# A change to a kernel

A Trainium2 kernel in raw Bass. Each change is traced through the code before it is run; then its result is given, and at the end why.

## The inputs

From the reference program:

~~~python
kernel_name = 'mk_perceiver_d2_seqx_r8_9fe096'
~~~

The reference program's inputs, by name, type and shape:

~~~text
x: float32 [32, 64, 512]
ctx_4096: float32 [32, 128, 512]
L0_xattn_Wq: float32 [1536, 512]
L0_xattn_Wk: float32 [384, 512]
L0_xattn_Wv: float32 [384, 512]
L0_xattn_Wo: float32 [512, 1536]
L0_attn_Wq: float32 [512, 512]
L0_attn_bq: float32 [512]
L0_attn_Wk: float32 [512, 512]
L0_attn_bk: float32 [512]
L0_attn_Wv: float32 [512, 512]
L0_attn_bv: float32 [512]
L0_attn_Wo: float32 [512, 512]
L0_attn_bo: float32 [512]
L0_ffn_gate_w: float32 [512, 8]
L0_ffn_up_w: float32 [512, 1024]
L0_ffn_down_w: float32 [1024, 512]
L0_ffn_fc1_w: float32 [512, 256]
L0_ffn_fc2_w: float32 [256, 512]
L0_ffn_expert_w: float32 [256, 256]
L0_ffn_ln_gamma: float32 [512]
L0_ffn_ln_beta: float32 [512]
L1_xattn_Wq: float32 [512, 4096]
L1_xattn_Wk: float32 [512, 512]
L1_xattn_Wv: float32 [512, 512]
L1_xattn_Wo: float32 [4096, 512]
L1_attn_Wq: float32 [512, 512]
L1_attn_Wk: float32 [512, 128]
L1_attn_Wv: float32 [512, 128]
L1_attn_Wo: float32 [512, 512]
L1_ffn_W: float32 [512, 512]
L1_ffn_b: float32 [512]
~~~

## The kernel

This version passes the check below. Parts that the changes do not touch are left out, as marked.

~~~python
from contextlib import ExitStack
import numpy as np
import concourse.bass as bass
from concourse import mybir
F32 = mybir.dt.float32
BF16 = mybir.dt.bfloat16
ALU = mybir.AluOpType
ACT = mybir.ActivationFunctionType
AX = mybir.AxisListType
P = 128
B, L, D = 32, 64, 512
S = 128
KC = D // P
NT = B * L // P
GB = 4
# ... lines 16 to 20 left out
HI, LO = 0, 1
# ... lines 22 to 24 left out
class Cross:
    def __init__(self, name, heads, hd):
# ... lines 27 to 31 left out
        self.fills = [("q", n) for n in range(self.nh // 2)] + [("kc", 0), ("kl", 0), ("vc", 0), ("vl", 0)]
        self.nf = len(self.fills)
        self.nqk = self.nf - 2
# ... lines 35 to 42 left out
class Self:
    def __init__(self, name, rope):
        self.name, self.rope = name, rope
        self.kvc = 1 if rope else KC
        if rope:
            self.fills = [("q", 0), ("r", 0), ("q", 1), ("r", 1), ("k", 0), ("r", 2), ("v", 0), ("v", 1)]
            self.chunks = [("wq", 0, KC), ("wk", 0, KC), ("wv", 0, KC), ("wo", 0, KC)]
        else:
            self.fills = [("q", 0), ("q", 1), ("k", 0), ("k", 1), ("v", 0), ("v", 1)]
            self.chunks = [("wq", 0, KC), ("wk", 0, KC), ("wv", 0, KC), ("wo", 0, KC), ("bv", 0, 1), ("bo", 0, 1)]
        self.nf = len(self.fills)
        self.nrope = 3 if rope else 0
class Ffn:
    name = "L0_ffn"
    hidden, lat, experts = 1024, 256, 8
    fills = [("f", 0), ("u", 0), ("u", 1), ("u", 2), ("u", 3), ("e", 0), ("g", 0), ("g", 1)]
    nf = len(fills)
# ... lines 60 to 66 left out
UNITS = 2 * GB
QX = 4
# ... lines 69 to 72 left out
def build(nc, a, out, layers=6):
    ctx = ExitStack()
    with ctx:
# ... lines 76 to 179 left out
        names = ("ident_set ident_ok const_ok x_out credits scratch_in "
                 "ln_stat ln_mv ln_var ln_rstd ln_xn "
                 "w_hi w_free ctx_hi ctx_ok "
                 "proj_full proj_hi proj_free s_full s_free nmax nbias_ok exp_ok rinv_ok p_ok "
# ... lines 184 to 188 left out
        sm = {n: sem(n) for n in names}
# ... lines 190 to 199 left out
        def block_of(kind, c, **raised):
            plan.append((kind, dict(done), c))
            for n, k in raised.items():
                done[n] += k
        for n in range(layers):
            if n < 5:
                c = (X0, A0, F0, X1, A1)[n]
                block_of("prep", c, ln_stat=1, ln_mv=1, ln_var=1, ln_rstd=1, ln_xn=NT, proj_full=NT, proj_hi=NT,
                         proj_free=NT, w_hi=len(c.chunks), w_free=len(c.chunks))
            if n in (0, 3):
                c = X0 if n == 0 else X1
                f, j, t = KV * NG * c.nf, KV * B, KV * NT
                block_of("cross", c, proj_full=f, proj_hi=f, proj_free=f, s_full=j * c.sbanks, nmax=j,
# ... lines 213 to 215 left out
            if n in (1, 4):
                c = A0 if n == 1 else A1
                f, j = NG * c.nf, NG * UNITS
                block_of("self", c, proj_full=f, proj_hi=f, proj_free=f, s_full=j, nmax=j, summed=j, shifted=j,
                         qlo_ok=NT * QX, qlo2_ok=NT * QX, exp_ok=j, rinv_ok=j, p_ok=j, t_full=j, t_hi=j, t_free=j,
                         pv_full=NT, pv_hi=NT, pv_free=NT, o_full=NT, o_free=NT, xg=NG, qm_ok=NT * QX, vx_ok=NT * 2,
                         rope_ok=NG * c.nrope, rot_ok=NG * c.nrope, rope_lo=NG * c.nrope, zero_ok=1)
            if n == 2:
                c = F0
                f = NG * c.nf
                block_of("ffn0", c, proj_full=f, proj_hi=f, proj_free=f, h_hi=NG * 4, h_ok=NG * 4, gate_ok=NT,
# ... lines 227 to 258 left out
        def w_split_lo(dve, t0w, c, n, h):
            dve.wait_ge(sm["w_hi"], t0w + h * len(c.chunks) + (n + 1))
            hi, stage = chunk_dst(c, HI, n)
            lo, _ = chunk_dst(c, LO, n)
# ... lines 263 to 271 left out
                kind, n = fill
                hd = c.hd
                if kind == "q":
                    return (ps[0:hd, :].rearrange("p (h b t) -> p h b t", h=2, b=GB),
                            q_view(c, par, part)[:, :, 2 * n:2 * n + 2, :].rearrange("p b h t -> p h b t"))
                if kind == "kc":
                    return ps[0:hd, :].rearrange("p (b t) -> p b t", b=GB), kT[0:hd, par, part, :, 0:S]
                if kind == "kl":
                    return (ps[0:hd, 0:GB * L].rearrange("p (b t) -> p b t", b=GB),
                            kT[0:hd, par, part, :, S:KEYS])
                if kind == "vc":
                    return (ps[:, 0:GB * hd].rearrange("p (b t) -> p b t", b=GB), v_view(c, par, part)[:, 0:GB, :])
                return (ps[:, 0:GT * hd].rearrange("p (b t) -> p b t", b=GT),
                        v_view(c, par, part)[:, GB:GB + GT, :])
            return views
        def cross_order(c, fill, ctx, seam):
            order, fills = [], iter(range(c.nf) if fill else ())
            def take(k):
                for n in (n for _, n in zip(range(k), fills)):
                    order.append(("fill", n, 1))
            if c.nf == 8:
                before, after = ([1, 1, 2, 0], [1, 1, 0, 1]) if not seam else ([0, 0, 1, 3], [0, 1, 1, 1])
            else:
                before, after = ([1, 0, 1, 0], [1, 1, 0, 1]) if not seam else ([0, 0, 1, 1], [0, 1, 1, 1])
            weights = iter(c.proj_w if seam else ())
            for b in range(GB):
                if ctx:
                    order.append(("ctx", b, 2))
                if seam and b < 2:
                    order += [("w", n, 1) for _, n in zip(range((len(c.proj_w) + 1 - b) // 2), weights)]
                take(before[b])
                if b < GB - 1:
                    order.append(("scores", b + 1, 0))
                elif fill:
                    order.append(("scores", 0, 1))
                order.append(("turn", b, 0))
                if b < GB - 1:
                    order += [("exp", b + 1, 0), ("norm", b + 1, 0)]
                elif fill:
                    order += [("exp", 0, 1), ("norm", 0, 1)]
                if b == 2:
                    order.append(("out", 0, 0))
                take(after[b])
                order.append(("pv", b, 0))
            take(c.nf)
            order.append(("out", 1, 0))
            if seam:
                order += [("w", n, 1) for n in c.out_w]
            return order
        def cross_walk(c, eng, step):
            def run(what, n, ahead, U, par, h, g, seam=False):
                if what == "w":
                    step(what, n, None, None, h + 1, None)
                elif ahead and seam:
                    step(what, n, U + ahead, (par + ahead) % 2, h + 1, 0)
                else:
                    step(what, n, U + ahead, (par + ahead) % 2, h, g)
            for k in range(KC):
                step("ctx", k, 0, 0, 0, 0)
            for n in range(c.nf):
                step("fill", n, 0, 0, 0, 0)
            for k in range(KC):
                step("ctx", k, 1, 1, 0, 1)
            for what in ("scores", "exp", "norm"):
                step(what, 0, 0, 0, 0, 0)
            def head(h, last):
                with eng.Fori(0, NG // 2 - 1) as i:
                    for par in (0, 1):
                        for what, n, ahead in cross_order(c, True, True, False):
                            run(what, n, ahead, h * NG + i * 2 + par, par, h, i * 2 + par)
                for par in (0, 1):
                    for what, n, ahead in cross_order(c, par == 0 or not last, not last, par == 1 and not last):
                        run(what, n, ahead, h * NG + (NG - 2 + par), par, h, NG - 2 + par, par == 1)
            with eng.Fori(0, KV - 1) as h:
                head(h, False)
            head(KV - 1, True)
        def swdst(c, part, name, i, n):
            m = D if name in ("wq", "wo", "bv", "bo") else c.kvc * P
            return sw[name][:, part, i:i + n, 0:m], P, m
        def fwdst(c, part, name, i, n):
# ... lines 352 to 362 stand in the diff
                if not (last and ahead):
                    order.append((what, n, ahead))
            for u in range(UNITS + 1):
                if u:
                    put("pv", u - 1)
                if u in (UNITS // 2, UNITS):
# ... lines 369 to 382 stand in the diff
        def ffn_order(c, last):
            order = [("fill", n, 1) for n in range(4) if not last] + [("down", 0, 0)]
            return order + [("fill", n, 1) for n in range(4, 8) if not last] + [("down", 1, 0)]
        def walk(eng, first, order, c, step):
            for what, n in first:
                step(what, n, 0, 0)
            with eng.Fori(0, NG // 2 - 1) as i:
                for par in (0, 1):
                    for what, n, ahead in order(c, False):
                        step(what, n, i * 2 + (par + ahead), (par + ahead) % 2)
            for par in (0, 1):
                for what, n, ahead in order(c, par == 1):
# ... lines 395 to 404 stand in the diff
            return sk[:, par, part, 0:1, :] if m == 2 else sq[:, par, part, 2 * m:2 * m + 2, :]
        def spread(eng, t0, c, n, U, par, part):
            tile, piece = divmod(n, QX)
            nq = 4 if c.rope else 2
            eng.wait_ge(sm["proj_free"], 2 + t0["proj_full"] + U * c.nf + nq)
            if c.rope:
                eng.wait_ge(sm["rope_lo"], t0["rope_lo"] + U * c.nrope + 2)
            if tile == 1:
                eng.wait_ge(sm["s_full"], t0["s_full"] + U * UNITS)
            elif not (isinstance(U, int) and U == 0):
                eng.wait_ge(sm["s_full"], t0["s_full"] + U * UNITS - UNITS // 2)
            for h in range(piece * HPC // QX, (piece + 1) * HPC // QX):
                if part == LO and (h % 2 == 0) != (eng is nc.scalar):
                    continue
                src = sq[:, par, part, :, tile * P:(tile + 1) * P].rearrange("p c (b t) -> p c b t", b=2)
                if part == HI:
                    e = eng.tensor_scalar(qm[:, tile, part, :, :, h, :], src, hmask[:, h:h + 1], None, ALU.mult)
                elif eng is nc.gpsimd:
                    e = eng.tensor_tensor(qm[:, tile, part, :, :, h, :], src,
                                          hmask[:, h:h + 1].unsqueeze(2).unsqueeze(3).to_broadcast([P, KC, 2, L]), ALU.mult)
                else:
                    e = eng.activation(qm[:, tile, part, :, :, h, :], src, ACT.Copy, scale=hmask[:, h:h + 1])
            return e
        def unit(u):
            b, half = divmod(u, 2)
            return b, b // 2, b % 2, 2 * half
        def xtile(t):
            return X[:, bass.ds(t, 1), :].rearrange("p o d -> p (o d)")
        def carry(eng, col):
            if eng is nc.gpsimd:
                eng.tensor_tensor(carrier[:, col:col + 1], neghalf[:, 0:1], neghalf[:, 0:1], ALU.mult)
            else:
                eng.memset(carrier[:, col:col + 1], 0.0)
        block = ctx.enter_context(nc.Block())
        @block.sync
        def _(sp):
            for n in sm:
                if n not in once:
                    sp.sem_inc(sm[n], START)
            for slot in range(XT):
                sp.sem_inc(xt_out[slot], 16)
            for n in range(NT // PREP_T):
                sp.dma_start(X[:, n * PREP_T:(n + 1) * PREP_T, :],
                             a["x"].rearrange("(t p) d -> p t d", p=P)[:, n * PREP_T:(n + 1) * PREP_T, :]).then_inc(x_in[n], 16)
            sp.dma_start(consts[:, :], a["consts"]).then_inc(sm["bias_in"], 16)
            sp.dma_start(bqk[:, :, :], a["L0_attn_bqk"]).then_inc(sm["bias_in"], 16)
            def chunk_in(t0, c, n, h=0):
                name, i, k = c.chunks[n]
                nm = c.name
                if isinstance(c, Cross):
                    w = c.nh * c.hd if name == "wq" else c.hd
                    if name == "wo":
                        src = a[nm + "_Wo"].rearrange("(v h p) m -> v p h m", p=c.hd, h=c.nh)[bass.ds(h, 1), :, i:i + k, :].rearrange("o p h m -> (o p) h m")
                    else:
                        src = a[nm + "_W" + name[1]].rearrange("(k p) m -> p k m", p=P)[:, i:i + k, bass.ds(h * w, w)]
                elif isinstance(c, Ffn):
                    src = a[nm + "_" + name + "_w"].rearrange("(k p) m -> p k m", p=P)[:, i:i + k, :]
                elif name in ("bv", "bo"):
                    src = a[nm + "_" + name].rearrange("(o k m) -> o k m", o=1, k=1).to_broadcast([P, 1, D])
                else:
                    src = a[nm + "_W" + name[1]].rearrange("(k p) m -> p k m", p=P)[:, i:i + k, :]
                sp.wait_ge(sm["w_free"], t0["w_hi"] + h * len(c.chunks) + (n + 1))
                _, stage = chunk_dst(c, HI, n)
                sp.dma_start(stage, src).then_inc(w_in[n % 2], 16)
            def prep(t0, c):
                nw, sent = len(c.chunks), 2
                for n in (0, 1):
                    chunk_in(t0, c, n)
                split = 0
                for what, f in prep_order(c):
                    if what == "w":
                        split += 1
                    elif what == "tile":
                        while sent < min(split + 2, nw):
                            chunk_in(t0, c, sent)
                            sent += 1
                        sp.wait_ge(sm["proj_free"], 2 + t0["proj_full"] + f + 1)
                        sp.dma_start(scratch[f].rearrange("p s k t -> p (s k t)"),
                                     xt[:, f % XT].rearrange("p s k t -> p (s k t)")).then_inc(xt_out[f % XT], 16)
                for n in range(sent, nw):
# ... lines 485 to 488 left out
            def cross(t0, c):
# ... lines 490 to 497 left out
                def group_in(U, par, gi):
                    sp.wait_ge(sm["ctx_ok"], t0["ctx_ok"] + (U - 1) * KC)
                    ctx_load(U, par, gi)
                    sp.wait_ge(sm["proj_full"], t0["proj_full"] + (U - 1) * c.nf)
# ... lines 502 to 523 left out
            def groups_in(t0, c):
                scratch_whole(t0)
                with sp.Fori(0, NG // 2) as i:
                    for par in (0, 1):
                        sp.wait_ge(sm["proj_full"], t0["proj_full"] - c.nf + (i * 2 + par) * c.nf)
# ... lines 529 to 564 left out
        def _(pool):
# ... lines 566 to 580 left out
            def cross(t0, c):
                def step(what, n, U, par, h, g):
# ... lines 583 to 586 left out
                    elif what == "scores":
# ... lines 588 to 599 left out
            def self_(t0, c):
# ... lines 601 to 603 left out
                def step(what, n, U, par):
                    if what == "fill" and c.fills[n][0] == "r":
                        m = c.fills[n][1]
# ... lines 607 to 610 left out
                        pool.wait_ge(sm["proj_hi"], t0["proj_full"] + U * c.nf + (n + 1))
                        hi, lo = (rope_dst(m, par, x) for x in (HI, LO))
                        pool.tensor_tensor(lo, rt1[:, 0:w].rearrange("p (c t) -> p c t", t=GT * P), hi, ALU.subtract).then_inc(sm["rope_lo"], 1)
                    if what == "qx":
                        spread(pool, t0, c, n, U, par, LO).then_inc(sm["qlo2_ok"], 1)
                    if what == "sum":
                        Q, s = t0["exp_ok"] + U * UNITS + n, n % SCB
# ... lines 618 to 620 left out
            def ffn0(t0, c):
                pool.wait_ge(sm["gb_in"], 32)
                def step(what, n, U, par):
                    if what == "fill" and c.fills[n][0] == "u":
                        m = c.fills[n][1]
# ... lines 626 to 657 left out
        def _(act):
# ... lines 659 to 668 left out
            def cross(t0, c):
                def step(what, n, U, par, h, g):
# ... lines 671 to 680 left out
                    if what == "fill":
                        src, dst = fill_io(c, c.fills[n], par, HI)(proj_ps[n % 2])
                        act.wait_ge(sm["proj_full"], t0["proj_full"] + U * c.nf + (n + 1))
# ... lines 684 to 691 left out
                    elif what == "turn":
# ... lines 693 to 703 left out
            def self_(t0, c):
                act.wait_ge(sm["zero_ok"], t0["zero_ok"] + 1)
                act.wait_ge(sm["bias_in"], 32)
                def step(what, n, U, par):
                    if what == "fill":
                        kind, m = c.fills[n]
                        ps = proj_ps[n % 2]
                        F = t0["proj_full"] + U * c.nf + (n + 1)
                        if kind in "qk" and not c.rope:
# ... lines 713 to 730 left out
                    elif what == "qx":
                        spread(act, t0, c, n, U, par, LO).then_inc(sm["qlo_ok"], 1)
                    elif what == "vx":
                        act.wait_ge(sm["proj_free"], 2 + t0["proj_full"] + U * c.nf + c.nf)
# ... lines 735 to 747 left out
                    elif what == "scores":
                        act.wait_ge(sm["shifted"], t0["shifted"] + U * UNITS + (n + 1))
                        act.activation(sc[:, n % SCB], sc[:, n % SCB], ACT.Exp, scale=HD ** -0.5).then_inc(sm["exp_ok"], 1)
                    elif what == "turn":
                        act.wait_ge(sm["t_full"], t0["t_full"] + U * UNITS + (n + 1))
# ... lines 753 to 757 left out
            def ffn0(t0, c):
                def step(what, n, U, par):
                    if what == "fill":
                        kind, m = c.fills[n]
                        ps = proj_ps[n % 2]
                        F = t0["proj_full"] + U * c.nf + (n + 1)
                        act.wait_ge(sm["proj_full"], F)
                        two = ps[:, :].rearrange("p (c t) -> p c t", c=2)
                        if kind == "u":
                            act.activation(relu32, ps[:, :], ACT.Relu).then_inc(sm["proj_hi"], 1)
                            act.wait_ge(sm["proj_free"], 2 + F)
# ... lines 769 to 807 left out
        def _(dve):
            dve.memset(credit[:, 0:1], 0.0).then_inc(sm["proj_free"], 2)
# ... lines 810 to 818 left out
            def prep(t0, c):
                x_final(t0)
                for what, f in prep_order(c):
# ... lines 822 to 840 left out
                    else:
                        dve.wait_ge(sm["proj_hi"], t0["proj_full"] + f + 1)
                        dve.tensor_tensor(xt[:, f % XT, LO], bank[f % 2][:, :].rearrange("p (k t) -> p k t", k=KC),
                                          xt[:, f % XT, HI], ALU.subtract).then_inc(sm["proj_free"], 1)
            def cross(t0, c):
                def step(what, n, U, par, h, g):
# ... lines 847 to 852 left out
                    if what == "fill":
                        src, lo = fill_io(c, c.fills[n], par, LO)(proj_ps[n % 2])
                        _, hi = fill_io(c, c.fills[n], par, HI)(proj_ps[n % 2])
                        dve.wait_ge(sm["proj_hi"], t0["proj_full"] + U * c.nf + (n + 1))
                        dve.tensor_tensor(lo, src, hi, ALU.subtract).then_inc(sm["proj_free"], 1)
                    elif what == "scores":
# ... lines 859 to 867 left out
                    elif what == "turn":
# ... lines 869 to 885 left out
            def self_(t0, c):
                dve.wait_ge(sm["bias_in"], 32)
                def step(what, n, U, par):
                    if what == "fill":
                        kind, m = c.fills[n]
                        ps = proj_ps[n % 2]
                        F = t0["proj_full"] + U * c.nf + (n + 1)
                        if kind in "qk" and not c.rope:
# ... lines 894 to 900 left out
                            e.then_inc(sm["proj_free"], 1)
                        elif kind in "qk":
# ... lines 903 to 906 left out
                            dve.tensor_tensor(rt1[:, 0:g * L].rearrange("p (g t) -> p g t", g=g), ps[:, 0:g * L].rearrange("p (g t) -> p g t", g=g),
                                              cos.unsqueeze(1).to_broadcast([P, g, L]), ALU.mult).then_inc(sm["proj_free"], 1)
                        elif kind == "r":
                            g = GB * (1 if m == 2 else 2)
                            dve.wait_ge(sm["proj_full"], F)
                            dve.tensor_tensor(rt2[:, 0:g * L].rearrange("p (g t) -> p g t", g=g), ps[:, 0:g * L].rearrange("p (g t) -> p g t", g=g),
                                              sin.unsqueeze(1).to_broadcast([P, g, L]), ALU.mult).then_inc(sm["proj_free"], 1)
                            dve.wait_ge(sm["proj_free"], 2 + F)
                            dve.memset(credit[:, 7:8], 0.0).then_inc(sm["rot_ok"], 1)
                        else:
                            dve.wait_ge(sm["proj_hi"], F)
                            dve.tensor_tensor(sv[:, LO, m, 0:c.kvc * P], ps[:, 0:c.kvc * P], sv[:, HI, m, 0:c.kvc * P],
                                              ALU.subtract).then_inc(sm["proj_free"], 1)
                    elif what == "qx":
                        spread(dve, t0, c, n, U, par, HI).then_inc(sm["qm_ok"], 1)
                    elif what == "scores":
                        Q, s = t0["exp_ok"] + U * UNITS + n, n % SCB
                        dve.wait_ge(sm["s_full"], t0["s_full"] + U * UNITS + (n + 1))
                        rows = score_ps[n % 2][:, :].rearrange("p (g k) -> p g k", g=HPC)
                        dve.tensor_reduce(smax[:, s], rows, AX.X, ALU.max, negate=True).then_inc(sm["nmax"], 1)
                        dve.wait_ge(sm["nmax"], t0["nmax"] + U * UNITS + (n + 1))
                        dve.tensor_tensor(sc[:, s], rows, smax[:, s].unsqueeze(2).to_broadcast([P, HPC, L]), ALU.add).then_inc(sm["shifted"], 1)
                    elif what == "sum":
                        Q, s = t0["exp_ok"] + U * UNITS + n, n % SCB
                        dve.wait_ge(sm["exp_ok"], Q + 1)
                        dve.tensor_reduce(ssum[:, s], sc[:, s], AX.X, ALU.add).then_inc(sm["summed"], 1)
                        dve.wait_ge(sm["summed"], t0["summed"] + U * UNITS + (n + 1))
                        dve.reciprocal(sinv[:, s], ssum[:, s]).then_inc(sm["rinv_ok"], 1)
                    elif what == "turn":
                        dve.wait_ge(sm["t_hi"], t0["t_hi"] + U * UNITS + (n + 1))
# ... lines 937 to 945 left out
            def ffn0(t0, c):
                def step(what, n, U, par):
                    if what == "fill":
                        kind, m = c.fills[n]
                        ps = proj_ps[n % 2]
                        F = t0["proj_full"] + U * c.nf + (n + 1)
                        dve.wait_ge(sm["proj_hi"], F)
                        two = ps[:, :].rearrange("p (c t) -> p c t", c=2)
                        if kind == "u":
                            dve.wait_ge(sm["h_ok"], t0["h_ok"] + U * 4 + m)
                            dve.scalar_tensor_tensor(out=sq32, in0=ps[:, :], scalar=0.0, in1=relu32,
                                                     op0=ALU.max, op1=ALU.mult).then_inc(sm["proj_free"], 1)
                        elif kind == "f":
                            dve.tensor_tensor(fT[:, LO], two, fT[:, HI], ALU.subtract).then_inc(sm["proj_free"], 1)
                        elif kind == "e":
                            dve.tensor_tensor(eT[:, par, LO], two, eT[:, par, HI], ALU.subtract).then_inc(sm["proj_free"], 1)
                        else:
                            carry(dve, 1)
                            dve.max(top8[:, m], logits[:, m]).then_inc(sm["proj_free"], 1)
                            dve.wait_ge(sm["proj_free"], 2 + F)
# ... lines 966 to 1061 left out
        def _(pe):
# ... lines 1063 to 1075 left out
            def prep(t0, c):
                for f in range(NT):
                    pe.wait_ge(sm["ln_xn"], t0["ln_xn"] + f + 1)
                    pe.wait_ge(sm["proj_free"], t0["proj_full"] + f + 1)
# ... lines 1080 to 1082 left out
            def cross(t0, c):
# ... lines 1084 to 1086 left out
                def step(what, n, U, par, h, g):
# ... lines 1088 to 1090 left out
                    if what == "fill":
                        kind, m = c.fills[n]
                        ps = proj_ps[n % 2]
                        pe.wait_ge(sm["proj_free"], t0["proj_full"] + U * c.nf + (n + 1))
# ... lines 1095 to 1119 left out
                        else:
                            for t in range(GT):
                                for k in range(KC):
                                    mm = product(ps[:, t * hd:(t + 1) * hd], lambda s: xg[:, par, t, s, k, :],
                                                 lambda s: w(wv, s, k, 0, hd), k == 0, k == KC - 1)
                        mm.then_inc(sm["proj_full"], 1)
                    elif what == "scores":
                        if n == 0:
                            pe.wait_ge(sm["proj_free"], 2 + t0["proj_full"] + U * c.nf + c.nqk)
                        pe.wait_ge(sm["exp_ok"], J)
                        for j in range(c.pairs):
                            mm = product(score_ps[j // 2][:, (j % 2) * KEYS:(j % 2 + 1) * KEYS],
                                         lambda s: q_view(c, par, s)[:, n, 2 * j:2 * j + 2, :].rearrange("p h t -> p (h t)"),
                                         lambda s: kT[0:hd, par, s, n, :], True, True)
                            if j % 2 == 1:
                                mm.then_inc(sm["s_full"], 1)
                    elif what == "turn":
                        pe.wait_ge(sm["p_ok"], J + 1)
                        pe.wait_ge(sm["t_free"], J + 1)
                        c0 = S if n % 2 == 0 else L
                        w_ = L if n % 2 == 0 else P
                        for j in range(c.pairs):
                            pe.transpose(turn_ps[0][:, j * P:(j + 1) * P], probs[:, n % 2, j, 0:S], identf[:, :])
                            mm = pe.transpose(turn_ps[1][0:w_, j * P:(j + 1) * P], probs[:, n % 2, j, c0:c0 + w_], identf[:, :])
                        mm.then_inc(sm["t_full"], 1)
                    elif what == "pv":
                        pe.wait_ge(sm["t_free"], J + 2)
                        if n == 0:
                            pe.wait_ge(sm["proj_free"], 2 + t0["proj_full"] + U * c.nf + c.nf)
                        pe.wait_ge(sm["pv_free"], t0["pv_free"] + U * GB + (n + 1))
                        m = c.nh * L
                        product(pv_ps[0:hd, 0:m], lambda s: v_view(c, par, s)[:, n, :], lambda s: pT1[:, s, 0:m], True, False)
                        product(pv_ps[0:hd, 0:m], lambda s: v_view(c, par, s)[:, GB + n // 2, :],
                                lambda s: pT2[:, n % 2, s, 0:m], False, True).then_inc(sm["pv_full"], 1)
                    elif what == "out":
                        pe.wait_ge(sm["pv_free"], U * GB + t0["pv_free"] + (2 * n + 3))
                        pe.wait_ge(sm["o_free"], t0["o_free"] + U * GT + (n + 1))
                        if n == 0:
                            pe.wait_ge(sm["w_free"], 2 + t0["w_hi"] + h * c.nw)
                        for q_ in range(c.nh):
                            mm = product(out_ps[:, :], lambda s: att[0:hd, s, q_ * P:(q_ + 1) * P],
                                         lambda s: wo[0:hd, s, q_ * D:(q_ + 1) * D], q_ == 0, q_ == c.nh - 1)
                        mm.then_inc(sm["o_full"], 1)
                pe_start(t0)
                cross_walk(c, pe, step)
            def self_(t0, c):
                pe_start(t0)
                pe.wait_ge(sm["w_free"], 2 + t0["w_hi"])
                kw = c.kvc * P
                def step(what, n, U, par):
                    if what == "fill":
                        kind, m = c.fills[n]
                        ps = proj_ps[n % 2]
                        pe.wait_ge(sm["proj_free"], t0["proj_free"] + U * c.nf + (n + 1))
                        if n == 0:
                            pe.wait_ge(xg_in[par], 8 * GT * t0["xg"] + (U - par) * (8 * GT) + 16 * GT)
                        if kind in "qk":
                            w = sw["wq" if kind == "q" else "wk"]
                            for j in range(1 if kind == "k" and c.rope else 2):
                                ch = 2 * m + j
                                for k in range(KC):
                                    mm = product(ps[:, j * GT * P:(j + 1) * GT * P], lambda s: w[:, s, k, ch * P:(ch + 1) * P],
                                                 lambda s: xg[:, par, :, s, k, :], k == 0, k == KC - 1)
                        elif kind == "r":
                            wd = GT * P * (1 if m == 2 else 2)
                            pe.wait_ge(sm["proj_hi"], t0["proj_hi"] + U * c.nf + n)
                            mm = pe.matmul(ps[:, 0:wd], perm, raw32[:, 0:wd], start=True, stop=True)
                        else:
                            for k in range(KC):
                                mm = product(ps[:, 0:kw], lambda s: xg[:, par, m, s, k, :], lambda s: sw["wv"][:, s, k, 0:kw],
                                             k == 0, k == KC - 1 and c.rope)
                            if not c.rope:
                                for s in (HI, LO):
                                    mm = pe.matmul(ps[:, :], row0[:, :], sw["bv"][:, s, 0, :], start=False, stop=s == LO,
                                                   skip_group_check=True)
                        mm.then_inc(sm["proj_full"], 1)
                    elif what == "scores":
                        _, tile, bt, c0 = unit(n)
                        pe.wait_ge(sm["shifted"], t0["shifted"] + U * UNITS + n - 1)
                        if n % 4 == 0:
                            pe.wait_ge(sm["qm_ok"], t0["qm_ok"] + U * (GT * QX) + (tile + 1) * QX)
                            pe.wait_ge(sm["qlo_ok"], t0["qlo_ok"] + U * (GT * QX) + (tile + 1) * QX)
                            pe.wait_ge(sm["qlo2_ok"], t0["qlo2_ok"] + U * (GT * QX) + (tile + 1) * QX)
                            pe.wait_ge(sm["proj_free"], 2 + t0["proj_free"] + U * c.nf + c.nf)
                            if c.rope:
                                pe.wait_ge(sm["rope_lo"], t0["rope_lo"] + U * c.nrope + c.nrope)
                        tok = (tile * 2 + bt) * L
                        pe.matmul(score_ps[n % 2][:, :], identb[:, :], maskb[:, :].unsqueeze(1).to_broadcast([P, HPC, L]), start=True, stop=False, skip_group_check=True)
                        for ci in range(2):
                            for t in range(2):
                                for j in range(2):
                                    at = ((ci * 2 + t) * 2 + j) * L
                                    kc = 0 if c.rope else c0 + ci
                                    mm = product(score_ps[n % 2][:, at:at + L],
                                                 lambda s: qm[:, tile, s, c0 + ci, bt, 4 * j + 2 * t:4 * j + 2 * t + 2, :].rearrange("p h t -> p (h t)"),
                                                 lambda s: sk[:, par, s, kc, tok:tok + L], False, True)
                        mm.then_inc(sm["s_full"], 1)
                    elif what == "turn":
                        pe.wait_ge(sm["p_ok"], t0["p_ok"] + U * UNITS + (n + 1))
                        pe.wait_ge(sm["t_free"], t0["t_free"] + U * UNITS + n)
                        for g in range(4):
                            mm = pe.transpose(turn_ps[n % 2][:, g * P:(g + 1) * P],
                                              sc[:, n % SCB, 2 * g:2 * g + 2, :].rearrange("p g k -> p (g k)"), identf[:, :])
                        mm.then_inc(sm["t_full"], 1)
                    elif what == "pv":
                        _, tile, bt, c0 = unit(n)
                        pe.wait_ge(sm["t_free"], 2 + t0["t_free"] + U * UNITS + n)
                        if n % 4 == 0:
                            pe.wait_ge(sm["vx_ok"], t0["vx_ok"] + U * (GT * 2) + (tile + 1) * 2)
                            pe.wait_ge(sm["pv_free"], t0["pv_free"] + U * GT + (tile + 1))
                        for ci in range(2):
                            at = (c0 + ci) * P + bt * L
                            for th in range(4):
                                kc = 0 if c.rope else c0 + ci
                                col = (ci * 4 + th) * L
                                mm = product(pv_ps[:, at:at + L], lambda s: vx[:, tile, s, bt, kc, th, :],
                                             lambda s: spT[:, n % 2, s, col:col + L], th == 0, th == 3)
                        if n % 4 == 3:
                            mm.then_inc(sm["pv_full"], 1)
                    elif what == "out":
                        pe.wait_ge(sm["pv_free"], 1 + t0["pv_free"] + U * GT + (n + 1))
                        pe.wait_ge(sm["o_free"], t0["o_free"] + U * GT + (n + 1))
                        for k in range(KC):
                            mm = product(out_ps[:, :], lambda s: satt[:, s, k, :], lambda s: sw["wo"][:, s, k, :],
                                         k == 0, k == KC - 1 and c.rope)
                        if not c.rope:
                            for s in (HI, LO):
                                mm = pe.matmul(out_ps[:, :], row0[:, :], sw["bo"][:, s, 0, :], start=False, stop=s == LO,
                                               skip_group_check=True)
                        mm.then_inc(sm["o_full"], 1)
                walk(pe, self_first(c), self_order, c, step)
            def ffn0(t0, c):
                pe_start(t0)
                pe.wait_ge(sm["w_free"], 2 + t0["w_hi"])
                def step(what, n, U, par):
                    if what == "fill":
                        kind, m = c.fills[n]
                        ps = proj_ps[n % 2]
                        pe.wait_ge(sm["proj_free"], t0["proj_free"] + U * c.nf + (n + 1))
                        if n == 0:
                            pe.wait_ge(xg_in[par], 8 * GT * t0["xg"] + (U - par) * (8 * GT) + 16 * GT)
                        if kind in "uf":
                            w = fw["up" if kind == "u" else "fc1"]
                            for j in range(2):
                                ch = 2 * m + j
                                for k in range(KC):
                                    mm = product(ps[:, j * GT * P:(j + 1) * GT * P], lambda s: w[:, s, k, ch * P:(ch + 1) * P],
                                                 lambda s: xg[:, par, :, s, k, :], k == 0, k == KC - 1)
                        elif kind == "e":
                            pe.wait_ge(sm["proj_free"], 2 + t0["proj_free"] + U * c.nf + 1)
                            for j in range(2):
                                for k in range(2):
                                    mm = product(ps[:, j * GT * P:(j + 1) * GT * P],
                                                 lambda s: fw["expert"][:, s, k, j * P:(j + 1) * P],
                                                 lambda s: fT[:, s, k, :], k == 0, k == 1)
                        else:
                            for k in range(KC):
                                mm = product(ps[:, 0:8], lambda s: xg[:, par, m, s, k, :], lambda s: fw["gate"][:, s, k, :],
                                             k == 0, k == KC - 1)
                        mm.then_inc(sm["proj_full"], 1)
                    elif what == "down":
                        N = U * GT + n
                        pe.wait_ge(sm["h_ok"], t0["h_ok"] + U * 4 + 4)
                        pe.wait_ge(sm["proj_free"], 2 + t0["proj_free"] + U * c.nf + 6)
                        pe.wait_ge(sm["sh_ok"], t0["sh_ok"] + N)
                        for k in range(8):
                            mm = product(out_ps[:, :], lambda s: hT[:, par, s, k, n * P:(n + 1) * P],
# ... lines 1287 to 1294 left out
            def ffn1(t0):
                pe_start(t0)
                pe.wait_ge(sm["proj_free"], 2 + t0["proj_free"])
# ... lines 1298 to 1301 left out
                def turn(i, t):
# ... lines 1303 to 1309 left out
                with pe.Fori(0, NT // PREP_T) as i:
                    pe.wait_ge(sm["xq_ok"], START + i + 1)
                    turn(i, 0)
                    for t in range(PREP_T):
                        if t + 1 < PREP_T:
                            turn(i, t + 1)
# ... lines 1316 to 1346 left out
def _layout(inputs):
# ... lines 1348 to 1368 left out
    return {k: np.ascontiguousarray(v) for k, v in arr.items()}
def kernel(**inputs):
# ... lines 1371 to 1374 left out
    aps = {k: nc.dram_tensor(f"in_{k}", v.shape, mybir.dt.from_np(v.dtype), kind="ExternalInput").ap()
           for k, v in arr.items()}
    out = nc.dram_tensor("out_x", (B * L, D), F32, kind="ExternalOutput").ap()
    build(nc, aps, out)
    r = _run(nc, [{f"in_{k}": v for k, v in arr.items()}], core_ids=[0])
    return r.results[0]["out_x"].reshape(B, L, D)
~~~

## The check

Each version is built for the chip and then run in the instruction-level simulator with its race detector on. The run must end, and the outputs must be finite and agree with the reference within bounds. A version can fail by a data race, a semaphore race, a deadlock, NaN or inf, wrong values, a read of memory that it has not written, or a refusal by the build. The simulator fills memory that was never written with NaN and refuses most reads of bytes that still belong to an earlier tile.

## Change 1, to the kernel above

~~~diff
--- before.py
+++ after.py
@@ -352,11 +352,13 @@
             return fw[name][:, part, i:i + n, :], P, fw[name].shape[-1]
         def self_order(c, last):
             order = []
-            fills = {0: [0], 1: [1, 2], 2: [3], 3: [4], 4: [5], 5: [6, 7]} if c.rope else {n: [n] for n in range(c.nf)}
-            spreads = {0: [(QX + 2, 0)], 1: [(QX + 3, 0)], 3: [(0, 1), (1, 1)], 4: [(2, 1)], 5: [(3, 1)],
-                       6: [(QX, 1)], 7: [(QX + 1, 1)]}
-            if not c.rope:
-                spreads = {0: [(QX + 3, 0)]} | {u - 1: [(n, 1) for n, _ in s] for u, s in spreads.items() if u > 1} | {7: [(QX + 2, 1)]}
+            if c.rope:
+                fills = {0: [0], 1: [1, 2], 2: [3, 4], 3: [5], 4: [6], 5: [7]}
+                spreads = {3: [0, 1], 4: [2, 3]}
+            else:
+                fills = {n: [n] for n in range(c.nf)}
+                spreads = {2: [0, 1], 3: [2], 4: [3]}
+            spreads |= {UNITS - 3 + n: [QX + n] for n in range(QX)}
             values = {1: (2, 0), 2: (3, 0), 6: (0, 1), 7: (1, 1)}
             def put(what, n, ahead=0):
                 ahead, n = (ahead, n) if what in ("fill", "qx", "vx") else divmod(n, UNITS)
@@ -369,14 +371,14 @@
                     put("pve", 2 * u // UNITS - 1)
                 for n in fills.get(u, []):
                     put("fill", n, 1)
-                for n, ahead in spreads.get(u, []):
-                    put("qx", n, ahead)
+                for n in spreads.get(u, []):
+                    put("qx", n, 1)
                 if u in values:
                     put("vx", *values[u])
                 if u:
                     put("sum", u + 2)
                     put("turn", u + 1)
-                    put("scores", u + 3)
+                    put("scores", u + 4)
                 if u in (UNITS // 2, UNITS):
                     put("out", 2 * u // UNITS - 1)
             return order
@@ -395,10 +397,8 @@
                     step(what, n, NG - 2 + par + ahead, (par + ahead) % 2)
         def self_first(c):
             return [("fill", n) for n in range(c.nf)] + [("qx", n) for n in range(QX)] + [("vx", 0), ("vx", 1)] + \
-                [("scores", 0), ("scores", 1), ("sum", 0), ("qx", QX), ("qx", QX + 1)] + \
-                ([] if c.rope else [("qx", QX + 2)]) + [
-                 ("sum", 1), ("turn", 0), ("scores", 2),
-                 ("sum", 2), ("turn", 1), ("scores", 3)]
+                [("scores", 0), ("scores", 1), ("sum", 0), ("qx", QX), ("qx", QX + 1), ("sum", 1), ("scores", 2),
+                 ("turn", 0), ("qx", QX + 2), ("sum", 2), ("scores", 3), ("turn", 1), ("qx", QX + 3), ("scores", 4)]
         def ffn_first(c):
             return [("fill", n) for n in range(c.nf)]
         def rope_dst(m, par, part):
~~~

### Trace

1. The hunks, in order.
   - `self_order` tables: the rope fills become `{0:[0],1:[1,2],2:[3,4],3:[5],4:[6],5:[7]}`. The non-rope fills stay `{n:[n]}`, which is 0..5 at u=0..5. The `qx` placement moves (`qm`, `sq`, `qm_ok`, `qlo_ok`, `qlo2_ok`).
   - Body of the u loop: every `qx` is now `ahead`=1, and `put("scores", u + 3)` becomes `put("scores", u + 4)` (`sc`, `smax`, `score_ps`, `s_full`, `shifted`).
   - `self_first`: all eight `qx` for group 0, and scores 0..4 instead of 0..3.

2. Spread coverage. `UNITS = 2 * GB` = 8 and `QX` = 4. The added entries are `{UNITS-3+n: [QX+n]}`, so 5:[4], 6:[5], 7:[6], 8:[7]. Non-rope has 2:[0,1], 3:[2], 4:[3]; rope has 3:[0,1], 4:[2,3]. The keys do not collide, so `|=` loses nothing, and u=8 lies inside `range(UNITS + 1)`. Eight pieces are issued per group for U+1, and `self_first` issues pieces 0..7 of group 0. The counts match `qm_ok=NT * QX` (NT=16, eight per group over eight groups).

3. Coverage of the walk. `self_first` gives scores 0..4, sum 0..2 and turn 0..1. In the loop, u=1..8 gives scores 5..12, sum 3..10 and turn 2..9. Each body therefore leaves the next group with scores 0..4, sum 0..2 and turn 0..1 done, as the prologue does. For the last group the ahead ones are dropped. No unit is skipped or doubled.

4. Can a spread overwrite `qm` while scores read it? For tile 0 of group U, `spread` waits for `s_full` at `t0 + U*UNITS - UNITS//2`, which is the completion of units 0..3 (`unit(n)` gives tile n//4) of group U-1. For tile 1 it waits for `t0 + U*UNITS`, all eight units. PE issues score 7 at u=3, while piece 4 comes at u=5, so neither wait asks for a score placed later. That hazard closes with those waits.

5. Are the inputs of the spreads ready? The spread waits for `proj_free` at `2 + t0 + U*nf + nq`, with nq=2 non-rope or 4 rope. Non-rope: fills 0 and 1 are at u=0 and 1, pieces 0 and 1 at u=2. Rope: fill 3 is at u=2, pieces 0 and 1 at u=3, and the `rope_lo` count of 2 is met by r fills 1 and 3. This closes.

6. `sc` slots. In the prologue scores 2 now precedes turn 0, so units 0, 1 and 2 are live together. In the loop, scores u+4 follows turn u+1, leaving u+2, u+3 and u+4 live. The value of `SCB` is left out. With 4 slots, scores u+4 lands in the slot of unit u, whose turn was issued earlier on PE; the Trainium skill's TensorE page says matmuls complete in program order, and DVE waits on `s_full` from the later scores, so the old slot is free. A smaller `SCB` could not be judged from the printed lines.

7. `score_ps[n % 2]`: PE scores n waits for `shifted` at `t0 + U*UNITS + n - 1`, so units up to n-2 have been read out of the bank. Scores 4 in the prologue waits for three shifted units, 0..2, which DVE produces from its scores 0..2 steps, placed before it. This closes.

8. `sv` has no `par`. Rope fill 6 is now at u=4 and 7 at u=5. The readers `vx` 2 and 3 of the current group are at u=1 and 2 on ScalarE, before ScalarE's `proj_hi` for those fills; the DVE write waits for `proj_hi`. For the DVE write the order remains even with the earlier fills, as ScalarE is a strict FIFO queue. The body of `vx` is left out in part.

9. Now the PE waits of the moved `scores`. At `n % 4 == 0` PE executes:
   `pe.wait_ge(sm["qm_ok"], t0["qm_ok"] + U * (GT * QX) + (tile + 1) * QX)`
   `pe.wait_ge(sm["proj_free"], 2 + t0["proj_free"] + U * c.nf + c.nf)`.
   For tile 0 of the next group, pieces 0..3 are at u≤4, and spreads precede scores within a u, so the `qm_ok` wait can be met. For tile 1, scores 12 is at u=8 and piece 7 is also at u=8 but earlier. Does the second wait also hold?

10. The first scores of the next group: `put("scores", u + 4)` at u=4 gives 8, and `divmod(8, 8)` = (1, 0), so the step is ("scores", 0, U+1). Before the change `u + 3` = 8 came at u=5.

11. The `proj_free` count. DVE gives 2 credits at the start (`dve.memset(credit...).then_inc(sm["proj_free"], 2)`), then one increment per fill. A PE fill n waits for `t0 + U*nf + n + 1`, which the two credits let run two ahead. With the leading 2, the scores wait means all `c.nf` fills of group U+1 have been consumed by DVE.

12. Non-rope, first loop trip, par=0, so U+1 = 1 and nf=6. The demanded value is t0+2+6+6 = t0+14. The PE sequence by u is: fill 0 at u=0, fill 1 at u=1, 2 at u=2, 3 at u=3, 4 at u=4, then at u=4 sum, turn 5 and scores 0 ahead. Fill 5 comes only at u=5. Increments that can have come: 2 credits, 6 for group 0, and 5 for group 1 (fills 0..4) = t0+13. The value stops one short.

13. Can the sixth come from elsewhere? DVE's fill 5 is a v fill; it waits for `proj_hi`, whose ScalarE producer needs the fill's PSUM product, and PE raises `proj_full` only in its own fill step. That step is behind the blocked wait in PE's program. DVE's `proj_free` increments in this block are one per fill, and the later ones are behind this fill. Every compute engine sees the same order list, so nothing fills the gap.

14. Rope is the same: nf=8, fill 7 is at u=5, fills 0..6 by u=4. Required t0+2+8+8 = t0+18, reachable t0+17. A hang there too, in whichever self block comes first.

15. Other edges. The prologue has all fills ahead of scores 0, so it does not stop there. Scores 4 at the end of the prologue has n%4==0 and asks for the same full set of group 0, already issued, and for `qm_ok` 8, pieces 0..7 placed before it. The hang is met in the first trip of the loop.

16. Weighing. The certain fault is PE waiting at u=4 for the consumption of a fill it issues at u=5; it holds on every schedule and in both kinds of self block. The open point is the `sc` depth, which would matter earlier, in the prologue, only if `SCB` were 2. The forecast is a deadlock in the first self block, on `proj_free` at the PE scores step for group 1.

Verdict before the run: it deadlocks (chance of passing: 2 in 100).

### Result

The version deadlocked.

~~~text
DeadlockException: Deadlock detected!
simulate(): machine quiescent with 44 timeline(s) still parked — deadlock:
  core 0 I-13416: parked on SemWait { wait: SyncWait { sync_type: semaphore, id: 117, ant_name: Some("proj_free"), wait_mode: sem_ge_reg, wait_value: None, wait_reg: Some("PE_tmp_13413") }, receive_overhead_ns: 29 }
~~~

## Trying a fix

Step 12, with step 14 for rope, found it: the message's parked `PE` wait on `proj_free` fits the demand t0+14 against t0+13; its register hides the value. Scores need only q, k and r fills, so the wait should exclude the two v fills, keeping their placement after `pv` 4.

~~~diff
--- before.py
+++ after.py
@@ -1201,5 +1201,5 @@
                             pe.wait_ge(sm["qlo_ok"], t0["qlo_ok"] + U * (GT * QX) + (tile + 1) * QX)
                             pe.wait_ge(sm["qlo2_ok"], t0["qlo2_ok"] + U * (GT * QX) + (tile + 1) * QX)
-                            pe.wait_ge(sm["proj_free"], 2 + t0["proj_free"] + U * c.nf + c.nf)
+                            pe.wait_ge(sm["proj_free"], 2 + t0["proj_free"] + U * c.nf + c.nf - 2)
                             if c.rope:
                                 pe.wait_ge(sm["rope_lo"], t0["rope_lo"] + U * c.nrope + c.nrope)
~~~

The wait now asks for four fills non-rope and six rope, all issued by u=3, before scores 0 of the next group. `sq` and `sk` are complete by then, with `rope_lo` covering rotation; `vx` keeps its own full wait before reading `sv`. DVE raises the later counts in order. The remaining risk is a slot or scratch hazard in left-out lines, above all the depth `SCB`, which the deadlock could have hidden. Chance of passing: 82 in 100.

The patched version passed the check.

The run confirms that PE now gets past this wait in the simulator; the patched version was not run on a chip. The patch cures the fault and gives up no part of the change. The try's claim that `sq` and `sk` are complete at the lower count rests partly on left-out ScalarE and DVE lines for the q and k fills; the pass covers it only in the simulator. One phrase of the try is wrong: "keeping their placement after `pv` 4". `2: [3, 4], 3: [5], 4: [6], 5: [7]` and `{n: [n] for n in range(c.nf)}` put the first v fill at u=4, before `pv` 4; only the second follows it.

## Why change 1 failed

The rule comes from the code: a wait must not need an increment that depends on a later step of the same engine. In the old order the last fill and scores 0 of the next group were both at u=5, fill first, which protected the wait. A chip would hang too; the Trainium skill's page on debugging hangs names unsatisfiable semaphore waits as a cause.

The trace in hindsight. The forecast was right, and by the real cause. Steps 10 to 12 decided it, and step 14 has the rope counts right. Step 6 and the end of step 16 rested on the left-out value of `SCB`; the patched version keeps the same order of scores and turns and passes, so that doubt is settled for the simulator. Step 13 relied partly on left-out ScalarE lines for `proj_hi`. Step 8 relied on the partly left-out `vx` body, and the same pass covers it in the simulator.

To carry over. When a step is moved earlier in an order that all compute engines walk, recount each wait inside it against the steps that now come before it on that engine, and check whether its threshold covers producers it does not read, as the v fills here.
